# A change to a kernel

A Trainium2 kernel in raw Bass. Each change is traced through the code before it is run; then its result is given, and at the end why.

## The inputs

From the reference program:

~~~python
kernel_name = 'mk_adj_preln_d1_adj_256_d006ec'
_drawn_inputs = setup_inputs
def setup_inputs(seed: int = 0):
    np.random.seed(seed)
    _w = jnp.asarray
    def _rec_inputs():
        import jax
        import jax.numpy as jnp
        _gk = jax.random.key(seed)
        x = -0.000929 + 1 * jax.random.normal(jax.random.fold_in(_gk, 1), (8192, 256), jnp.float32)
        _a = jax.random.bernoulli(jax.random.fold_in(_gk, 2), 0.00390625, (8192, 8192))
        _a = jnp.logical_or(_a, jnp.swapaxes(_a, -1, -2))
        _a = jnp.logical_or(_a, jnp.eye(8192, dtype=bool))
        _af = _a.astype(jnp.float32)
        _af = _af * jax.random.uniform(jax.random.fold_in(_gk, 3), (8192, 8192), jnp.float32, 0.05, 1)
        adj = _af
        return x, adj
    x, adj = _rec_inputs()
    def _L0_gnn_setup():
        import jax, jax.numpy as jnp
        import numpy as np
        N = 4096
        IN = 256
        H = 8
        D = 32
        ALPHA = 0.2
        key = jax.random.key(seed)
        ks = jax.random.split(key, 9)
        xav = lambda k, sh: jax.random.normal(k, sh, jnp.float32) * np.float32(np.sqrt(2.0 / (sh[0] + sh[-1])))
        return {'x': jax.random.normal(ks[0], (N, IN), jnp.float32), 'adj_matrix': jax.random.uniform(ks[1], (N, N), jnp.float32), 'W': xav(ks[2], (H * D, IN)), 'We': xav(ks[3], (H, 1)), 'be': jnp.zeros((H,), jnp.float32), 'a_src': xav(ks[4], (H, D)), 'a_dst': xav(ks[5], (H, D)), 'Wr': xav(ks[6], (H * D, IN)), 'br': jnp.zeros((H * D,), jnp.float32)}
    _L0_gnn_all = _L0_gnn_setup()
    _L0_gnn_in = {k: v for k, v in _L0_gnn_all.items() if k in ('W', 'We', 'be', 'a_src', 'a_dst', 'Wr', 'br', )}
    del _L0_gnn_all
    return {
        "x": x,
        "adj": adj,
        "L0_gnn_W": _L0_gnn_in["W"],
        "L0_gnn_We": _L0_gnn_in["We"],
        "L0_gnn_be": _L0_gnn_in["be"],
        "L0_gnn_a_src": _L0_gnn_in["a_src"],
        "L0_gnn_a_dst": _L0_gnn_in["a_dst"],
        "L0_gnn_Wr": _L0_gnn_in["Wr"],
        "L0_gnn_br": _L0_gnn_in["br"],
    }
def setup_inputs(seed=0):
    import zlib
    import numpy as np
    out = dict(_drawn_inputs(seed))
    spreads = {'L0_gnn_be': (0.0, 0.8), 'L0_gnn_br': (0.0, 0.1)}
    factors = {'L0_gnn_We': 4.996, 'L0_gnn_a_src': 3.188}
    for name, (base, spread) in spreads.items():
        noise = np.random.default_rng([zlib.crc32(name.encode()), seed]).standard_normal(out[name].shape)
        drawn = base * np.exp(spread * noise) if base else spread * noise
        out[name] = jnp.asarray(drawn.astype(out[name].dtype))
    for name, factor in factors.items():
        out[name] = (out[name] * factor).astype(out[name].dtype)
    return out
~~~

## The kernel

This version passes the check below. Parts that the changes do not touch are left out, as marked.

~~~python
import concourse.bass as bass
from concourse import mybir
from contextlib import ExitStack
F32 = mybir.dt.float32
BF16 = mybir.dt.bfloat16
I32 = mybir.dt.int32
ALU = mybir.AluOpType
ACT = mybir.ActivationFunctionType
AX = mybir.AxisListType
RMAX = bass.bass_isa.ReduceOp.max
P = 128
N, C = 8192, 256
H, D = 8, 32
CK = C // P
SLOPE = 0.2
RATIO = SLOPE / (1.0 - SLOPE)
EPS = 1e-5
T = N // P
XL = 8
IB = 1024
NIB = N // IB
NI = IB // P
JT = 2
JC = JT * P
NQ = N // JC
SLOTS = 4
RAW = 2
HALVES = 4 * JT
PR = 8
U = H
HW = D + 3
# ... lines 32 to 38 stand in the diff
    ctx = ExitStack()
    with ctx:
        def sb(name, shape, dt=F32):
            return ctx.enter_context(nc.sbuf_tensor(name, shape, dt))
# ... lines 43 to 48 stand in the diff
        pen = sb("pen", [P, NI, JC], BF16)
        adjT = sb("adjT", [P, 2, 2, JT, IB])
        ps = sb("ps", [P, PR, JT, IB])
        srow = sb("srow", [P, H, IB])
        table = sb("table", [P, SLOTS, JT, HX])
        resid = sb("resid", [P, NI, C])
# ... lines 55 to 60 stand in the diff
        eye = sb("eye", [P, P])
        zeros = sb("zeros", [P, 512], BF16)
        minus_eye = sb("minus_eye", [P, P])
        eye_bf = sb("eye_bf", [P, P], BF16)
        w_mag = sb("w_mag", [P, H])
        w_scale = sb("w_scale", [P, H])
        w_over = sb("w_over", [P, H])
        w_neg = sb("w_neg", [P, H], I32)
# ... lines 69 to 80 stand in the diff
        def part(n):
            used[0] += n
            assert used[0] <= H * IB
            return pool[:, used[0] - n:used[0]]
        wsb = part(2 * CK * C).rearrange("p (m o k) -> p m o k", m=2, o=CK)
        amat = part(CK * 2 * H).rearrange("p (o m) -> p o m", o=CK)
        acol = part(CK * 2).rearrange("p (o m) -> p o m", o=CK)
        wall = part(CK * (2 * C + 2 * H)).rearrange("p (k n) -> p k n", k=CK)
        br_all = part(C)
        w_all = part(H)
        w_abs = part(H)
        w_col = part(1)
        w_col_abs = part(1)
        w_col_mag = part(1)
        w_col_inv = part(1)
        w_col_over = part(1)
        stats = part(T * 6).rearrange("p (t s) -> p t s", s=6)
        mv = part(T * 2).rearrange("p (t s) -> p t s", s=2)
        rstd = part(T)
        nmr = part(T)
        xn = part(2 * C).rearrange("p (s c) -> p s c", s=2)
        xb = part(2 * C).rearrange("p (s c) -> p s c", s=2)
        hnT = part(2 * CK * P).rearrange("p (s k i) -> p s k i", s=2, k=CK)
# ... lines 104 to 109 stand in the diff
        NUM = [banks[0:HB], banks[HB:2 * HB]]
        DEN = banks[2 * HB:3 * HB]
        TB = banks[6:8]
        flip, projA, projB = banks[0:2], banks[2:4], banks[4:6]
# ... lines 114 to 119 stand in the diff
        x_here = [sem(f"x_here{g}") for g in range(XL)]
        amat_ready = sem("amat_ready")
        wsgn_step = sem("wsgn_step")
        wT_done = sem("wT_done")
# ... lines 124 to 131 left out
        flip_done = sem("flip_done")
        hnT_ready = sem("hnT_ready")
        proj_done = sem("proj_done")
        proj_read = sem("proj_read")
# ... lines 136 to 141 stand in the diff
        smax_spread = sem("smax_spread")
        shift_step = sem("shift_step")
        shift_ready = sem("shift_ready")
        adj_here = [sem(f"adj_here{s}") for s in range(RAW)]
# ... lines 146 to 149 left out
        kept = sem("kept")
        srow_here = [sem(f"srow_here{h}") for h in range(H)]
# ... lines 152 to 155 left out
        p_free = sem("p_free")
        sums_kept = sem("sums_kept")
        sums_turned = sem("sums_turned")
        rsum_ready = sem("rsum_ready")
# ... lines 160 to 166 stand in the diff
            sp.dma_start(wsb[:, 0], W.rearrange("(o p) k -> p o k", p=P)).then_inc(w_here, 16)
            sp.dma_start(wsb[:, 1], Wr.rearrange("(o p) k -> p o k", p=P)).then_inc(w_here, 16)
            sp.dma_start(acol[:, :, 0], a_dst.rearrange("(o g) d -> (g d) o", o=CK),
                         allow_slow_non_contiguous=True).then_inc(small_here, 16)
            sp.dma_start(acol[:, :, 1], a_src.rearrange("(o g) d -> (g d) o", o=CK),
                         allow_slow_non_contiguous=True).then_inc(small_here, 16)
            sp.dma_start(w_all[:, :], We.rearrange("h a -> a h").partition_broadcast(P)).then_inc(small_here, 16)
            sp.dma_start(w_col[0:H, :], We).then_inc(small_here, 16)
            sp.dma_start(be_all[:, :], be.partition_broadcast(P)).then_inc(small_here, 16)
            sp.dma_start(br_all[:, :], br.partition_broadcast(P)).then_inc(small_here, 16)
            for g in range(XL):
                n = T // XL
                sp.dma_start(xs[:, g * n:(g + 1) * n, :],
                             x[g * n * P:(g + 1) * n * P, :].rearrange("(t p) c -> p t c", p=P)).then_inc(x_here[g], 16)
            with sp.Fori(0, T // 2) as it:
                for k in range(2):
# ... lines 183 to 191 stand in the diff
                             .rearrange("(n p) j -> p n j", p=P)).then_inc(adj_here[s % RAW], 16)
            def load_table(jq, q, s):
                sp.wait_ge(step_free, q + 1)
                sp.dma_start(table[:, s], table_dram[bass.ds(jq * JC, JC), :]
                             .rearrange("(n p) c -> p n c", p=P)).then_inc(table_here[s], 16)
            with sp.Fori(0, NIB) as ib:
                with sp.Fori(0, NQ // SLOTS) as it:
                    for s in range(SLOTS):
                        load_adj(ib, it * SLOTS + s, ib * NQ + it * SLOTS + s, s)
                        load_table(it * SLOTS + s, ib * NQ + it * SLOTS + s, s)
            load_adj(0, 0, NIB * NQ, 0)
            sp.wait_ge(adj_here[0], (NIB * NQ // RAW + 1) * 16)
# ... lines 204 to 209 stand in the diff
            gp.memset(zeros[:, :], 0.0).then_inc(consts_ready, 1)
            gp.memset(minus_eye[:, :], 0.0).then_inc(eye_zero, 1)
# ... lines 212 to 217 stand in the diff
                                 pattern=[[-1, P]], channel_multiplier=1).then_inc(consts_ready, 1)
            for g in range(XL):
                gp.wait_ge(x_here[g], 16)
            gp.wait_ge(small_here, 16 * 6)
            with gp.Fori(0, T // 2) as it:
                for k in range(2):
                    t = it * 2 + k
                    gp.wait_ge(proj_read, t + 1)
                    gp.tensor_tensor(xb[:, k, :], xs[:, bass.ds(t, 1), :].rearrange("p a c -> p (a c)"),
# ... lines 227 to 234 stand in the diff
                nc.scalar.activation(wall[:, k, C + 2 * H:], flip[1][:, k * C:(k + 1) * C], ACT.Copy)
                nc.scalar.activation(wall[:, k, C:C + 2 * H], projA[0][:, k * 2 * H:(k + 1) * 2 * H],
                                     ACT.Copy).then_inc(wT_kept, 1)
            act.wait_ge(rstd_done, 1)
            nc.scalar.activation(rstd[:, :], nmr[:, :], ACT.Sqrt).then_inc(rstd_done, 1)
            act.wait_ge(norm_ready, 1)
            def normal(t, k):
                act.wait_ge(xn_free, t + 1)
                act.wait_ge(norm_ready, 1)
                if isinstance(t, int):
                    row, r, m = xs[:, t, :], rstd[:, t:t + 1], nmr[:, t:t + 1]
                else:
# ... lines 247 to 252 stand in the diff
                nc.scalar.activation(hnT[:, k], flip[k][:, 0:C].rearrange("p (k i) -> p k i", k=CK),
                                     ACT.Copy).then_inc(hnT_ready, 1)
            def factor(t, k):
                act.wait_ge(t_ready, t + 1)
                nc.scalar.activation(et[:, k, :], tt[:, k, :], ACT.Exp).then_inc(et_ready, 1)
            normal(0, 0)
            normal(1, 1)
            flipped(0, 0)
            with act.Fori(0, T // 2 - 1) as it:
                for k in range(2):
# ... lines 263 to 272 stand in the diff
                act.dma_start(srow[:, h:h + 1, :], ssrc_dram[h:h + 1, bass.ds(ib * IB, IB)].partition_broadcast(P))\
                   .then_inc(srow_here[h], 16)
# ... lines 275 to 282 stand in the diff
                load_srow(0, h)
            load_resid(0)
            act.wait_ge(shift_ready, 1)
            def keep(q, a, n):
                sign, j, half = n // (2 * JT), n // 2 % JT, n % 2
                act.wait_ge(tb_filled, q * HALVES + n + 1 + RAW * HALVES)
                nc.scalar.activation(adjT[:, a, sign, j, half * 512:half * 512 + 512], TB[n % 2][:, :],
                                     ACT.Copy).then_inc(kept, 1)
            def exp(q, h):
                act.wait_ge(sum_ready, q * U + h + 1)
                nc.scalar.activation(ps[:, h], ps[:, h], ACT.Exp, bias=shift[:, h:h + 1],
                                     scale=w_scale[:, h:h + 1]).then_inc(p_ready, 1)
            def keep_sums(ib):
                act.wait_ge(p_free, (ib + 1) * (NQ * U) + PR)
                for n, bank in enumerate(NUM[0] + NUM[1] + DEN):
                    ins = nc.scalar.activation(sums[:, n // HB, n % HB * 512:(n % HB + 1) * 512], bank[:, :],
                                               ACT.Copy)
                ins.then_inc(sums_kept, 1)
# ... lines 301 to 315 left out
            with act.Fori(0, NIB - 1) as ib:
                with act.Fori(1, last) as it:
                    group(ib, it)
                group(ib, last, end=True)
                group(ib + 1, 0, before=ib)
                store_result(ib)
                load_resid(ib + 1)
            with act.Fori(1, last) as it:
                group(NIB - 1, it)
# ... lines 325 to 330 stand in the diff
            dve.sem_inc(proj_read, 2)
# ... lines 332 to 340 stand in the diff
            for o in range(CK):
                for g in range(P // D):
                    for m in range(2):
                        h = o * (P // D) + g
                        ins = v.tensor_copy(amat[g * D:(g + 1) * D, o, m * H + h:m * H + h + 1],
                                            acol[g * D:(g + 1) * D, o, m:m + 1])
            ins.then_inc(amat_ready, 1)
            v.tensor_scalar(w_neg[:, :], w_all[:, :], 0.0, None, ALU.is_lt)
            v.scalar_tensor_tensor(w_col_abs[0:H, :], w_col[0:H, :], -1.0, w_col[0:H, :], ALU.mult, ALU.max)
            v.scalar_tensor_tensor(w_abs[:, :], w_all[:, :], -1.0, w_all[:, :], ALU.mult, ALU.max)\
# ... lines 351 to 353 left out
            v.tensor_scalar(w_mag[:, :], w_abs[:, :], TINY, None, ALU.max).then_inc(wsgn_step, 1)
# ... lines 355 to 357 left out
            v.reciprocal(w_abs[:, :], w_mag[:, :]).then_inc(wsgn_step, 1)
            dve.wait_ge(wsgn_step, 3)
            v.tensor_scalar(w_col_over[0:H, :], w_col_inv[0:H, :], -1.0, None, ALU.mult)
            v.tensor_scalar(w_over[:, :], w_abs[:, :], -1.0, None, ALU.mult).then_inc(wsgn_step, 1)
            dve.wait_ge(wsgn_step, 4)
            for t in range(T):
                if t % (T // XL) == 0:
                    dve.wait_ge(x_here[t // (T // XL)], 16)
                v.bn_stats(stats[:, t, :], xs[:, t, :]).then_inc(stat_done, 1)
            for t in range(T):
                dve.wait_ge(stat_done, t + 1)
                v.bn_aggr(mv[:, t, :], stats[:, t, :]).then_inc(aggr_done, 1)
            dve.wait_ge(aggr_done, T)
            v.tensor_scalar(nmr[:, :], mv[:, :, 1], EPS, None, ALU.add).then_inc(rstd_done, 1)
            dve.wait_ge(rstd_done, 2)
            v.reciprocal(rstd[:, :], rstd[:, :]).then_inc(rstd_done, 1)
            dve.wait_ge(rstd_done, 3)
            v.scalar_tensor_tensor(nmr[:, :], mv[:, :, 0], -1.0, rstd[:, :], ALU.mult, ALU.mult)\
             .then_inc(norm_ready, 1)
            def rest(t, k):
                dve.wait_ge(proj_done, t + 1)
# ... lines 379 to 384 stand in the diff
                dve.wait_ge(xb_ready, t + 1)
                v.tensor_tensor(rs[:, k, :], projB[k][:, 0:C], xb[:, k, :], ALU.add)
                dve.wait_ge(t_ready, t + 1)
                v.tensor_tensor(tab[:, k, H * HW:], tt[:, k, :], w_over[:, :], ALU.mult)
            def heads(t, k):
                dve.wait_ge(et_ready, t + 1)
                rows = tab[:, k, 0:H * HW].rearrange("p (h d) -> p h d", h=H)
                v.tensor_copy(rows[:, :, D + 1], et[:, k, :])
# ... lines 393 to 398 stand in the diff
            with dve.Fori(0, T // 2 - 1) as it:
                heads(it * 2, 0)
                rest(it * 2 + 1, 1)
                heads(it * 2 + 1, 1)
                rest(it * 2 + 2, 0)
            heads(T - 2, 0)
# ... lines 405 to 416 stand in the diff
            dve.wait_ge(shift_step, 3)
            v.tensor_scalar(shift[:, :], high[:, :], -1.0, None, ALU.mult).then_inc(shift_ready, 1)
            which = [v.value_load(w_neg[0:1, h:h + 1], min_val=0, max_val=1) for h in range(H)]
            def penalise(q, s):
                dve.wait_ge(adj_here[s % RAW], q * (16 // RAW) + 16 - (s % RAW) * (16 // RAW))
                if not (isinstance(q, int) and q == 0):
                    dve.wait_ge(tb_filled, q * HALVES + RAW * HALVES)
                v.tensor_scalar(pen[:, :, :], raw[:, s % RAW], 0.0, -BIG, ALU.is_le, ALU.mult).then_inc(pen_ready, 1)
            def signed(s, h):
                return adjT[:, s % 2, bass.ds(which[h], 1)].rearrange("p a j i -> p (a j) i")
            def maximum(q, s, h):
                dve.wait_ge(p_free, q * U + h + 1)
                for j in range(JT):
                    ins = v.scalar_tensor_tensor(
                        ps[:, h, j], srow[:, h, :], table[:, s, j, H * HW + h:H * HW + h + 1],
                        adjT[:, s % 2, bass.ds(which[h], 1), j, :].rearrange("p a i -> p (a i)"), ALU.add, ALU.max)
                ins.then_inc(max_ready, 1)
            def exponent(q, s, h):
                dve.wait_ge(max_ready, q * U + h + 1)
                v.scalar_tensor_tensor(ps[:, h], signed(s, h), RATIO, ps[:, h], ALU.mult, ALU.add)\
                 .then_inc(sum_ready, 1)
            def finish(ib):
                dve.wait_ge(sums_turned, ib + 1)
                dve.wait_ge(range_step, ib * 3 + 3)
                for b in range(HB):
                    n = NI // HB * H
                    den = DEN[b][:, :].rearrange("p (n g x) -> p n x g", n=NI // HB, g=G)[:, :, 0:H // G, :]
                    v.reciprocal(rsum[:, b * n:(b + 1) * n].rearrange("p (n r g) -> p n r g", r=H // G, g=G), den)\
                     .then_inc(rsum_ready, 1)
                dve.wait_ge(out_done, ib * 16 + 16)
                dve.wait_ge(rsum_ready, (ib + 1) * HB)
                for k, bank in enumerate(NUM[0] + NUM[1]):
                    rows = result[:, 2 * k:2 * k + 2, :].rearrange("p n (r g d) -> p (n r) g d", g=G, d=D)
                    acc = bank[:, :].rearrange("p (m g d) -> p m g d", g=G, d=D)
                    over = rsum[:, k * 2 * H:(k + 1) * 2 * H].rearrange("p (m g) -> p m g", g=G)
                    for g in (0, 2):
                        v.tensor_tensor(rows[:, :, g:g + 2, :], acc[:, :, g:g + 2, :],
                                        over[:, :, (g + 2) % G:(g + 2) % G + 2].unsqueeze(3)
                                        .to_broadcast([P, 4, 2, D]), ALU.mult).then_inc(scaled, 1)
                v.tensor_scalar(inlo[:, :], rsum[:, :], HI, None, ALU.is_le).then_inc(range_step, 1)
                dve.wait_ge(range_step, ib * 3 + 4)
                v.scalar_tensor_tensor(inrange[:, :], rsum[:, :], LO, inlo[:, :], ALU.is_ge, ALU.mult)\
                 .then_inc(range_step, 1)
                dve.wait_ge(range_step, ib * 3 + 5)
                v.tensor_tensor(fine[:, :], fine[:, :], inrange[:, :], ALU.mult).then_inc(range_step, 1)
                dve.wait_ge(scaled, (ib + 2) * 4 * HB)
                dve.wait_ge(resid_here, (ib + 1) * 16)
                v.tensor_tensor(result[:, :, :], result[:, :, :], resid[:, :, :], ALU.add).then_inc(result_ready, 1)
            def group(ib, it, start=False, first=False, finishing=None):
                for s in range(SLOTS):
                    q = ib * NQ + it * SLOTS + s
                    dve.wait_ge(table_here[s], q * (16 // SLOTS) + (16 - s * (16 // SLOTS)))
                    for h in range(H):
                        if h == 0:
                            dve.wait_ge(kept, (q + 2) * HALVES)
                        if first and s == 0:
                            dve.wait_ge(srow_here[h], ib * 16 + 16)
# ... lines 474 to 480 left out
                    if finishing is not None and s == 0:
                        finish(finishing)
            penalise(0, 0)
            group(0, 0, start=True, first=True)
            with dve.Fori(0, NIB - 1) as ib:
                with dve.Fori(1, NQ // SLOTS) as it:
                    group(ib, it)
                group(ib + 1, 0, first=True, finishing=ib)
            with dve.Fori(1, NQ // SLOTS) as it:
# ... lines 490 to 495 stand in the diff
            pe.sem_inc(xn_free, 2)
            pe.sem_inc(step_free, SLOTS - 1)
            pe.sem_inc(tb_filled, RAW * HALVES)
            pe.sem_inc(kept, HALVES)
            pe.sem_inc(p_free, PR)
# ... lines 501 to 508 left out
            for k in range(CK):
                for o in range(CK):
                    ins = mm(projA[0][:, k * 2 * H:(k + 1) * 2 * H], wsb[:, 0, o, k * P:(k + 1) * P],
                             amat[:, o, :], start=(o == 0), stop=(o == CK - 1))
            ins.then_inc(wT_done, 1)
            pe.wait_ge(wT_kept, CK)
            def flip_x(t, k):
                pe.wait_ge(xn_ready, t + 1)
                for c in range(CK):
                    ins = nc.tensor.transpose(flip[k][:, c * P:(c + 1) * P], xn[:, k, c * P:(c + 1) * P], eye[:, :])
                ins.then_inc(flip_done, 1)
            def project(t, k):
                pe.wait_ge(hnT_ready, t + 1)
                pe.sem_inc(xn_free, 1)
                pe.wait_ge(proj_read, t + 1)
# ... lines 524 to 529 left out
                for c in range(CK):
                    ins = mm(projB[k][0:H, C:C + P], wall[:, c, C + H:C + 2 * H], hnT[:, k, c, :],
                             start=(c == 0), stop=(c == CK - 1))
                ins.then_inc(proj_done, 1)
# ... lines 534 to 539 left out
            project(T - 2, 0)
            project(T - 1, 1)
            def flip_half(q, s, n):
                sign, j, half = n // (2 * JT), n // 2 % JT, n % 2
                pe.wait_ge(kept, q * HALVES + n + 7)
                bank = TB[n % 2]
                for c in range(4):
                    at = slice(c * P, (c + 1) * P)
                    mm(bank[:, at], pen[:, half * 4 + c, j * P:(j + 1) * P], eye_bf[:, :],
                       start=True, stop=False, skip_group_check=True)
# ... lines 550 to 563 stand in the diff
                        for h in range(H):
                            if h == 0:
                                pe.wait_ge(pen_ready, q + 2)
                            for n in range(2 * h, min(2 * h + 2, HALVES)):
                                flip_half(q + 1, s + 1, n)
                            if h % 2:
                                pe.wait_ge(p_ready, q * U + h + 1)
                                for j in range(JT):
                                    for b in range(HB):
                                        at = slice(b * 512, (b + 1) * 512)
                                        for m in (h - 1, h):
                                            g = m % G * D
                                            mm(NUM[m // G][b][g:g + D, :], table[:, s, j, m * HW:m * HW + D],
                                               ps[:, m, j, at], start=False, stop=False, skip_group_check=True)
                                        for m in (h - 1, h):
                                            g = (m + 2) % G * D
                                            c = m * HW + D + (1 - m // G)
                                            ins = mm(DEN[b][g:g + 2, :], table[:, s, j, c:c + 2],
                                                     ps[:, m, j, at], start=False, stop=False, skip_group_check=True)
                                ins.then_inc(p_free, 2)
# ... lines 584 to 599 stand in the diff
    import numpy as _np
    import concourse.bacc as _bacc
    from concourse import mybir as _mybir
    from concourse.bass_utils import run_bass_kernel_spmd as _run
    nc = _bacc.Bacc("TRN2", target_bir_lowering=False, num_devices=1)
    arrays, args = {}, []
    for name in _INS:
        a = _np.ascontiguousarray(inputs[name])
        arrays[f"in_{name}_dram"] = a
        args.append(nc.dram_tensor(f"in_{name}_dram", a.shape, _mybir.dt.from_np(a.dtype), kind="ExternalInput").ap())
# ... lines 610 to 615 left out
~~~

## The check

Each version is built for the chip and then run in the instruction-level simulator with its race detector on. The run must end, and the outputs must be finite and agree with the reference within bounds. A version can fail by a data race, a semaphore race, a deadlock, NaN or inf, wrong values, a read of memory that it has not written, or a refusal by the build. The simulator fills memory that was never written with NaN and refuses most reads of bytes that still belong to an earlier tile. The race detector takes semaphore waits and drains, with what follows from them, as order. Queue order serves between TensorE's matmuls and transposes, except in the row-tile case below; on another engine it does not order a compute instruction's write after an earlier compute instruction's read, whatever the distance. It also counts as data races, when nothing orders them, two engines on one PSUM bank and 32-partition quadrant, reads included; two matmuls from different row tiles of one tiling mode into one bank and quadrant; and two Pool instructions in which different Q7 cores both read or both write the same 16 partitions, the cores being counted from each operand's start partition. A wait on an engine's compute instruction covers its earlier compute instructions. Most reads of SBUF or PSUM bytes last written under another tensor's name are refused, padding included.

## Change 1, to the kernel above

~~~diff
--- before.py
+++ after.py
@@ -32,7 +32,8 @@
 HX = H * HW + H
 BIG = 2.0 ** 100
 TINY = 2.0 ** -70
-LO, HI = 1e-30, 1e25
+LO, HI = 1e-30, 0.0
+T_TOP, T_DEEP = 20.0, 80.0
 HB = IB // 512
 G = P // D
 def gat_layer(nc, x, adj, W, We, be, a_src, a_dst, Wr, br, out):
@@ -43,6 +44,7 @@
         def sem(name):
             return ctx.enter_context(nc.semaphore(name))
         table_dram = nc.dram_tensor("table_dram", [N, HX], F32).ap()
+        plain_dram = nc.dram_tensor("plain_dram", [N, C], F32).ap()
         resid_dram = nc.dram_tensor("resid_dram", [N, C], F32).ap()
         ssrc_dram = nc.dram_tensor("ssrc_dram", [H, N], F32).ap()
         raw = sb("raw", [P, RAW, NI, JC])
@@ -55,6 +57,11 @@
         result = sb("result", [P, NI, C])
         sums = sb("sums", [P, H // G + 1, IB])
         rsum = sb("rsum", [P, NI * H])
+        worst = sb("worst", [P, 1])
+        again = sb("again", [P, 1])
+        again_all = sb("again_all", [P, 1])
+        again_flag = sb("again_flag", [P, 1], I32)
+        unit_col = sb("unit_col", [P, 3])
         inlo = sb("inlo", [P, NI * H])
         inrange = sb("inrange", [P, NI * H])
         fine = sb("fine", [P, NI * H])
@@ -69,12 +76,17 @@
         be_all = sb("be_all", [P, H])
         tmax = sb("tmax", [P, H])
         smin = sb("smin", [P, H])
-        ends = sb("ends", [P, 2 * H])
-        ends_all = sb("ends_all", [P, 2 * H])
+        tmin = sb("tmin", [P, H])
+        ends = sb("ends", [P, 3 * H])
+        ends_all = sb("ends_all", [P, 3 * H])
         slope_t = sb("slope_t", [P, H])
         low = sb("low", [P, H])
         high = sb("high", [P, H])
         shift = sb("shift", [P, H])
+        rowmax = ps[:, 0:H // JT, :, :].rearrange("p s j i -> p (s j) i")
+        top = ps[:, H // JT:2 * H // JT, :, :].rearrange("p s j i -> p (s j) i")
+        plain = table[:, 1, :, :]
+        edge = resid[:, :, :].rearrange("p n c -> p (n c)").rearrange("p (j i) -> p j i", j=JT)
         xs = ps[:, :, :, :].rearrange("p s j i -> p (s j i)").rearrange("p (t c) -> p t c", c=C)
         pool = srow[:, :, :].rearrange("p h i -> p (h i)")
         used = [0]
@@ -104,6 +116,7 @@
         tt = part(2 * H).rearrange("p (s h) -> p s h", s=2)
         et = part(2 * H).rearrange("p (s h) -> p s h", s=2)
         tab = part(2 * HX).rearrange("p (s n) -> p s n", s=2)
+        hp = part(2 * C).rearrange("p (s c) -> p s c", s=2)
         rs = part(2 * C).rearrange("p (s c) -> p s c", s=2)
         ssT = part(2 * P).rearrange("p (s c) -> p s c", s=2)
         banks = [ctx.enter_context(nc.psum_tensor(f"bank{i}", [P, 512], F32)) for i in range(8)]
@@ -114,6 +127,7 @@
         consts_ready = sem("consts_ready")
         eye_zero = sem("eye_zero")
         amat_zero = sem("amat_zero")
+        unit_zero = sem("unit_zero")
         tab_zero = sem("tab_zero")
         w_here = sem("w_here")
         small_here = sem("small_here")
@@ -136,6 +150,8 @@
         t_ready = sem("t_ready")
         et_ready = sem("et_ready")
         tab_ready = sem("tab_ready")
+        hp_ready = sem("hp_ready")
+        hp_stored = sem("hp_stored")
         stored = sem("stored")
         smax_step = sem("smax_step")
         smax_ready = sem("smax_ready")
@@ -160,7 +176,33 @@
         scaled = sem("scaled")
         result_ready = sem("result_ready")
         range_step = sem("range_step")
+        fine_step = sem("fine_step")
         out_done = sem("out_done")
+        again_ready = sem("again_ready")
+        again_spread = sem("again_spread")
+        flag_ready = sem("flag_ready")
+        fast_done = sem("fast_done")
+        exact_adj = sem("exact_adj")
+        exact_table = sem("exact_table")
+        exact_plain = sem("exact_plain")
+        exact_used = sem("exact_used")
+        exact_pen = sem("exact_pen")
+        rowmax_step = sem("rowmax_step")
+        rowmax_ready = sem("rowmax_ready")
+        rowmax_spread = sem("rowmax_spread")
+        top_step = sem("top_step")
+        edge_step = sem("edge_step")
+        edge_ready = sem("edge_ready")
+        edge_p = sem("edge_p")
+        edge_free = sem("edge_free")
+        LAST = NIB * NQ + 1
+        def exact_count(ib, sweep, jq):
+            return ib * (2 * NQ) + sweep * NQ + jq
+        def if_again(eng, exact_pass):
+            eng.wait_ge(flag_ready, 1)
+            flag = eng.value_load(again_flag[0:1, 0:1], min_val=0, max_val=1)
+            with eng.If(flag == 1):
+                exact_pass()
         block = ctx.enter_context(nc.Block())
         @block.sync
         def _(sp):
@@ -183,9 +225,12 @@
                     t = it * 2 + k
                     sp.wait_ge(tab_ready, t + 1)
                     sp.dma_start(table_dram[bass.ds(t * P, P), :], tab[:, k, :]).then_inc(stored, 16)
+                    sp.wait_ge(hp_ready, t + 1)
+                    sp.dma_start(plain_dram[bass.ds(t * P, P), :], hp[:, k, :]).then_inc(hp_stored, 16)
                     sp.dma_start(resid_dram[bass.ds(t * P, P), :], rs[:, k, :]).then_inc(stored, 16)
                     sp.dma_start(ssrc_dram[:, bass.ds(t * P, P)], ssT[0:H, k, :]).then_inc(stored, 16)
             sp.wait_ge(stored, 16 * 3 * T + 16)
+            sp.wait_ge(hp_stored, 16 * T + 32)
             def load_adj(ib, jq, q, s):
                 sp.wait_ge(tb_filled, (q + 1) * HALVES)
                 sp.dma_start(raw[:, s % RAW], adj[bass.ds(ib * IB, IB), bass.ds(jq * JC, JC)]
@@ -204,6 +249,22 @@
             for h in range(H):
                 sp.wait_ge(srow_here[h], (NIB + 1) * 16)
             sp.wait_ge(out_done, 16 * NIB + 16)
+            sp.sem_inc(fast_done, 1)
+            def exact_pass():
+                sp.wait_ge(fast_done, 1)
+                sp.sem_inc(exact_used, 1)
+                with sp.Fori(0, NIB) as ib:
+                    with sp.Fori(0, 2) as sweep:
+                        with sp.Fori(0, NQ) as jq:
+                            sp.wait_ge(exact_used, (ib * 2 + sweep) * NQ + jq + 1)
+                            sp.dma_start(raw[:, 0], adj[bass.ds(ib * IB, IB), bass.ds(jq * JC, JC)]
+                                         .rearrange("(n p) j -> p n j", p=P)).then_inc(exact_adj, 16)
+                            sp.dma_start(table[:, 0], table_dram[bass.ds(jq * JC, JC), :]
+                                         .rearrange("(n p) c -> p n c", p=P)).then_inc(exact_table, 16)
+                            sp.dma_start(plain[:, :, 0:C], plain_dram[bass.ds(jq * JC, JC), :]
+                                         .rearrange("(n p) c -> p n c", p=P)).then_inc(exact_plain, 16)
+                sp.wait_ge(out_done, 16 * 2 * NIB + 16)
+            if_again(sp, exact_pass)
         @block.gpsimd
         def _(gp):
             gp.memset(eye[:, :], 0.0).then_inc(eye_zero, 1)
@@ -212,6 +273,9 @@
             gp.memset(eye_bf[:, :], 0.0).then_inc(eye_zero, 1)
             gp.memset(amat[:, :, :], 0.0).then_inc(amat_zero, 1)
             gp.memset(tab[:, :, :], 0.0).then_inc(tab_zero, 1)
+            gp.memset(unit_col[:, :], 0.0).then_inc(unit_zero, 1)
+            gp.wait_ge(unit_zero, 1)
+            gp.memset(unit_col[:, 1:2], 1.0).then_inc(unit_zero, 1)
             gp.wait_ge(eye_zero, 3)
             for m, one in ((eye, 1.0), (minus_eye, -1.0), (eye_bf, 1.0)):
                 gp.affine_select(out=m[:, :], in_=m[:, :], compare_op=ALU.not_equal, fill=one, base=0,
@@ -227,8 +291,19 @@
                                      br_all[:, :], ALU.add).then_inc(xb_ready, 1)
             gp.wait_ge(smax_ready, 1)
             gp.partition_all_reduce(ends_all[:, :], ends[:, :], P, RMAX).then_inc(smax_spread, 1)
+            gp.wait_ge(again_ready, 1)
+            gp.partition_all_reduce(again_all[:, :], again[:, :], P, RMAX).then_inc(again_spread, 1)
+            def exact_pass():
+                gp.wait_ge(fast_done, 1)
+                with gp.Fori(0, NIB) as ib:
+                    gp.wait_ge(rowmax_ready, ib + 1)
+                    gp.sem_inc(rowmax_spread, 1)
+                    for h in range(H):
+                        gp.partition_all_reduce(top[:, h, :], rowmax[:, h, :], P, RMAX).then_inc(rowmax_spread, 1)
+            if_again(gp, exact_pass)
         @block.scalar
         def _(act):
+            act.sem_inc(hp_stored, 32)
             act.wait_ge(wT_done, 1)
             for k in range(CK):
                 nc.scalar.activation(wall[:, k, 0:C], flip[0][:, k * C:(k + 1) * C], ACT.Copy)
@@ -247,6 +322,10 @@
                     row = xs[:, bass.ds(t, 1), :].rearrange("p a c -> p (a c)")
                     r, m = rstd[:, bass.ds(t, 1)], nmr[:, bass.ds(t, 1)]
                 nc.scalar.activation(xn[:, k, :], row, ACT.Relu, bias=m, scale=r).then_inc(xn_ready, 1)
+            def keep_h(t, k):
+                act.wait_ge(proj_done, t + 1)
+                act.wait_ge(hp_stored, 16 * t + 16)
+                nc.scalar.activation(hp[:, k, :], projA[k][:, 0:C], ACT.Copy).then_inc(hp_ready, 1)
             def flipped(t, k):
                 act.wait_ge(proj_read, t + 1)
                 act.wait_ge(flip_done, t + 1)
@@ -263,10 +342,14 @@
                     normal(it * 2 + k + 2, k)
                     flipped(it * 2 + k + 1, 1 - k)
                     factor(it * 2 + k, k)
+                    keep_h(it * 2 + k, k)
             flipped(T - 1, 1)
             factor(T - 2, 0)
+            keep_h(T - 2, 0)
             factor(T - 1, 1)
+            keep_h(T - 1, 1)
             act.wait_ge(stored, 16 * 3 * T + 16)
+            act.wait_ge(hp_stored, 16 * T + 32)
             act.wait_ge(xn_ready, T)
             act.wait_ge(xb_ready, T)
             def load_srow(ib, h):
@@ -275,8 +358,8 @@
             def load_resid(ib):
                 act.dma_start(resid[:, :, :], resid_dram[bass.ds(ib * IB, IB), :]
                               .rearrange("(n p) c -> p n c", p=P)).then_inc(resid_here, 16)
-            def store_result(ib):
-                act.wait_ge(result_ready, ib + 1)
+            def store_result(ib, before=0):
+                act.wait_ge(result_ready, ib + (before + 1))
                 act.dma_start(out[bass.ds(ib * IB, IB), :].rearrange("(n p) c -> p n c", p=P),
                               result[:, :, :]).then_inc(out_done, 16)
             for h in range(H):
@@ -325,6 +408,27 @@
             group(NIB - 1, last, end=True)
             keep_sums(NIB - 1)
             store_result(NIB - 1)
+            def exact_pass():
+                act.wait_ge(fast_done, 1)
+                with act.Fori(0, NIB) as ib:
+                    for h in range(H):
+                        act.wait_ge(srow_here[h], ib * 16 + (NIB + 1) * 16)
+                        load_srow(ib, h)
+                    with act.Fori(0, NQ) as jq:
+                        for n in range(HALVES):
+                            keep(exact_count(ib, 0, jq) + LAST, 0, n)
+                    with act.Fori(0, NQ) as jq:
+                        for n in range(HALVES):
+                            keep(exact_count(ib, 1, jq) + LAST, 0, n)
+                        for h in range(H):
+                            for j in range(JT):
+                                act.wait_ge(edge_ready, (ib * NQ + jq) * (U * JT) + h * JT + j + 1)
+                                nc.scalar.activation(edge[:, j, :], edge[:, j, :], ACT.Exp,
+                                                     scale=w_mag[:, h:h + 1]).then_inc(edge_p, 1)
+                    keep_sums(ib + NIB)
+                    load_resid(ib)
+                    store_result(ib, before=NIB)
+            if_again(act, exact_pass)
         @block.vector
         def _(dve):
             v = nc.vector
@@ -332,9 +436,9 @@
             dve.sem_inc(scaled, 4 * HB)
             dve.sem_inc(stored, 16)
             dve.sem_inc(out_done, 16)
-            dve.sem_inc(range_step, 3)
             v.memset(fine[:, :], 1.0)
             v.memset(tmax[:, :], -3.0e38)
+            v.memset(tmin[:, :], 3.0e38)
             v.memset(smin[:, :], 3.0e38).then_inc(smax_step, 1)
             dve.wait_ge(small_here, 16 * 6)
             dve.wait_ge(amat_zero, 1)
@@ -379,6 +483,7 @@
                 v.tensor_tensor(tt[:, k, :], projA[k][:, C:C + H], be_all[:, :], ALU.add).then_inc(t_ready, 1)
                 dve.wait_ge(smax_step, t + 1)
                 v.tensor_tensor(smin[:, :], projA[k][:, C + H:C + 2 * H], smin[:, :], ALU.min)
+                v.tensor_tensor(tmin[:, :], projA[k][:, C:C + H], tmin[:, :], ALU.min)
                 v.tensor_tensor(tmax[:, :], projA[k][:, C:C + H], tmax[:, :], ALU.max).then_inc(smax_step, 1)
                 dve.wait_ge(stored, 48 * t + 16)
                 v.tensor_scalar(ssT[0:H, k, :], projB[k][0:H, C:C + P], w_col_over[0:H, :], None, ALU.mult)
@@ -393,6 +498,7 @@
                 v.tensor_tensor(rows[:, :, 0:D], projA[k][:, 0:C].rearrange("p (h d) -> p h d", h=H),
                                 et[:, k, :].unsqueeze(2).to_broadcast([P, H, D]), ALU.mult).then_inc(tab_ready, 1)
                 dve.wait_ge(tab_ready, t + 1)
+                dve.wait_ge(hp_ready, t + 1)
                 dve.sem_inc(proj_read, 1)
             dve.wait_ge(tab_zero, 1)
             rest(0, 0)
@@ -405,12 +511,17 @@
             rest(T - 1, 1)
             heads(T - 1, 1)
             dve.wait_ge(smax_step, T + 1)
-            v.tensor_scalar(ends[:, H:], smin[:, :], -1.0, None, ALU.mult)
+            v.tensor_scalar(ends[:, H:2 * H], smin[:, :], -1.0, None, ALU.mult)
+            v.scalar_tensor_tensor(ends[:, 2 * H:], tmin[:, :], -1.0, be_all[:, :], ALU.mult, ALU.subtract)
             v.tensor_tensor(ends[:, 0:H], tmax[:, :], be_all[:, :], ALU.add).then_inc(smax_ready, 1)
             dve.wait_ge(smax_spread, 1)
             v.tensor_scalar(slope_t[:, :], ends_all[:, 0:H], SLOPE, None, ALU.mult).then_inc(shift_step, 1)
+            v.tensor_scalar(inlo[:, 0:H], ends_all[:, 0:H], T_TOP, None, ALU.is_le).then_inc(fine_step, 1)
+            dve.wait_ge(fine_step, 1)
+            v.scalar_tensor_tensor(fine[:, 0:H], ends_all[:, 2 * H:], T_DEEP, inlo[:, 0:H], ALU.is_le, ALU.mult)\
+             .then_inc(range_step, 3)
             dve.wait_ge(shift_step, 1)
-            v.scalar_tensor_tensor(low[:, :], ends_all[:, H:], 1.0 - SLOPE, slope_t[:, :], ALU.mult, ALU.add)\
+            v.scalar_tensor_tensor(low[:, :], ends_all[:, H:2 * H], 1.0 - SLOPE, slope_t[:, :], ALU.mult, ALU.add)\
              .then_inc(shift_step, 1)
             dve.wait_ge(shift_step, 2)
             v.tensor_tensor(high[:, :], low[:, :], ends_all[:, 0:H], ALU.max).then_inc(shift_step, 1)
@@ -490,6 +601,67 @@
                 group(NIB - 1, it)
             exponent(NIB * NQ - 1, SLOTS - 1, U - 1)
             finish(NIB - 1)
+            dve.wait_ge(range_step, NIB * 3 + 3)
+            v.tensor_reduce(worst[:, :], fine[:, :], AX.X, ALU.min).then_inc(fine_step, 1)
+            dve.wait_ge(fine_step, 2)
+            v.tensor_scalar(again[:, :], worst[:, :], 0.5, None, ALU.is_lt).then_inc(again_ready, 1)
+            dve.wait_ge(again_spread, 1)
+            v.tensor_copy(again_flag[:, :], again_all[:, :]).then_inc(flag_ready, 1)
+            def exact_pass():
+                dve.wait_ge(fast_done, 1)
+                def mask(n):
+                    dve.wait_ge(exact_adj, n * 16 + 16)
+                    v.tensor_scalar(pen[:, :, :], raw[:, 0], 0.0, -BIG, ALU.is_le, ALU.mult).then_inc(exact_pen, 1)
+                    dve.wait_ge(exact_table, n * 16 + 16)
+                    dve.wait_ge(exact_plain, n * 16 + 16)
+                    dve.wait_ge(kept, (n + (LAST + 2)) * HALVES)
+                def adj_of(h, j):
+                    return adjT[:, 0, bass.ds(which[h], 1), j, :].rearrange("p a i -> p (a i)")
+                def t_over(h, j):
+                    return table[:, 0, j, H * HW + h:H * HW + h + 1]
+                with dve.Fori(0, NIB) as ib:
+                    dve.wait_ge(result_ready, ib + NIB)
+                    v.memset(rowmax[:, :, :], -3.0e38).then_inc(rowmax_step, H)
+                    with dve.Fori(0, NQ) as jq:
+                        mask(exact_count(ib, 0, jq))
+                        for j in range(JT):
+                            for h in range(H):
+                                dve.wait_ge(rowmax_step, (ib * (NQ * JT + 1) + jq * JT) * H + j * H + h + 1)
+                                v.scalar_tensor_tensor(rowmax[:, h, :], adj_of(h, j), t_over(h, j), rowmax[:, h, :],
+                                                       ALU.subtract, ALU.max).then_inc(rowmax_step, 1)
+                        dve.wait_ge(rowmax_step, (ib * (NQ * JT + 1) + jq * JT) * H + (JT + 1) * H)
+                        dve.sem_inc(exact_used, 1)
+                    dve.sem_inc(rowmax_ready, 1)
+                    for h in range(H):
+                        dve.wait_ge(rowmax_spread, ib * (H + 1) + h + 2)
+                        dve.wait_ge(srow_here[h], ib * 16 + (NIB + 2) * 16)
+                        v.tensor_tensor(rowmax[:, h, :], top[:, h, :], srow[:, h, :], ALU.subtract).then_inc(top_step, 1)
+                        dve.wait_ge(top_step, ib * (3 * H + 1) + h * 3 + 1)
+                        v.scalar_tensor_tensor(rowmax[:, h, :], rowmax[:, h, :], SLOPE, rowmax[:, h, :],
+                                               ALU.mult, ALU.max).then_inc(top_step, 1)
+                        dve.wait_ge(top_step, ib * (3 * H + 1) + h * 3 + 2)
+                        v.scalar_tensor_tensor(top[:, h, :], top[:, h, :], -BIG / 2, rowmax[:, h, :],
+                                               ALU.is_gt, ALU.mult).then_inc(top_step, 1)
+                    dve.wait_ge(top_step, ib * (3 * H + 1) + 3 * H)
+                    dve.sem_inc(top_step, 1)
+                    with dve.Fori(0, NQ) as jq:
+                        mask(exact_count(ib, 1, jq))
+                        for h in range(H):
+                            for j in range(JT):
+                                u = (ib * NQ + jq) * (U * JT) + (h * JT + j)
+                                dve.wait_ge(edge_free, u + 1)
+                                v.scalar_tensor_tensor(edge[:, j, :], adj_of(h, j), t_over(h, j), srow[:, h, :],
+                                                       ALU.subtract, ALU.subtract).then_inc(edge_step, 1)
+                                dve.wait_ge(edge_step, u * 2 + 1)
+                                v.scalar_tensor_tensor(edge[:, j, :], edge[:, j, :], SLOPE, edge[:, j, :],
+                                                       ALU.mult, ALU.max).then_inc(edge_step, 1)
+                                dve.wait_ge(edge_step, u * 2 + 2)
+                                v.tensor_tensor(edge[:, j, :], edge[:, j, :], top[:, h, :], ALU.subtract)\
+                                 .then_inc(edge_ready, 1)
+                        dve.wait_ge(edge_free, (ib * NQ + jq) * (U * JT) + (U * JT + JT))
+                        dve.sem_inc(exact_used, 1)
+                    finish(ib + NIB)
+            if_again(dve, exact_pass)
         @block.tensor
         def _(pe):
             mm = nc.tensor.matmul
@@ -550,14 +722,27 @@
                     ins = mm(bank[:, at], raw[:, s % RAW, half * 4 + c, j * P:(j + 1) * P],
                              (minus_eye if sign else eye)[:, :], start=False, stop=True, skip_group_check=True)
                 ins.then_inc(tb_filled, 1)
+            def clear_sums(ib):
+                pe.wait_ge(scaled, (ib + 1) * 4 * HB)
+                for bank in NUM[0] + NUM[1] + DEN:
+                    mm(bank[:, :], zeros[:, 0:P], zeros[:, :], start=True, stop=False, skip_group_check=True)
+            def turn_sums(ib):
+                pe.wait_ge(sums_kept, ib + 1)
+                for n in range(NI):
+                    bank = (NUM[0] + NUM[1])[n // 2]
+                    for r in range(H // G):
+                        nc.tensor.transpose(bank[:, n % 2 * C + r * P:n % 2 * C + (r + 1) * P],
+                                            sums[:, r, n * P:(n + 1) * P], eye[:, :])
+                    b = n // (NI // HB)
+                    ins = nc.tensor.transpose(DEN[b][:, n % (NI // HB) * P:(n % (NI // HB) + 1) * P],
+                                              sums[:, H // G, n * P:(n + 1) * P], eye[:, :])
+                ins.then_inc(sums_turned, 1)
             pe.wait_ge(tab_ready, T)
             pe.wait_ge(pen_ready, 1)
             for n in range(HALVES):
                 flip_half(0, 0, n)
             with pe.Fori(0, NIB) as ib:
-                pe.wait_ge(scaled, (ib + 1) * 4 * HB)
-                for bank in NUM[0] + NUM[1] + DEN:
-                    mm(bank[:, :], zeros[:, 0:P], zeros[:, :], start=True, stop=False, skip_group_check=True)
+                clear_sums(ib)
                 with pe.Fori(0, NQ // SLOTS) as it:
                     for s in range(SLOTS):
                         q = ib * NQ + it * SLOTS + s
@@ -584,16 +769,37 @@
                             if h == 1:
                                 pe.wait_ge(p_free, q * U + PR)
                                 pe.sem_inc(step_free, 1)
-                pe.wait_ge(sums_kept, ib + 1)
-                for n in range(NI):
-                    bank = (NUM[0] + NUM[1])[n // 2]
-                    for r in range(H // G):
-                        nc.tensor.transpose(bank[:, n % 2 * C + r * P:n % 2 * C + (r + 1) * P],
-                                            sums[:, r, n * P:(n + 1) * P], eye[:, :])
-                    b = n // (NI // HB)
-                    ins = nc.tensor.transpose(DEN[b][:, n % (NI // HB) * P:(n % (NI // HB) + 1) * P],
-                                              sums[:, H // G, n * P:(n + 1) * P], eye[:, :])
-                ins.then_inc(sums_turned, 1)
+                turn_sums(ib)
+            def exact_pass():
+                pe.wait_ge(fast_done, 1)
+                pe.sem_inc(edge_free, JT)
+                with pe.Fori(0, NIB) as ib:
+                    clear_sums(ib + NIB)
+                    with pe.Fori(0, NQ) as jq:
+                        pe.wait_ge(exact_pen, exact_count(ib, 0, jq) + 1)
+                        for n in range(HALVES):
+                            flip_half(exact_count(ib, 0, jq) + LAST, 0, n)
+                    with pe.Fori(0, NQ) as jq:
+                        pe.wait_ge(exact_pen, exact_count(ib, 1, jq) + 1)
+                        for n in range(HALVES):
+                            flip_half(exact_count(ib, 1, jq) + LAST, 0, n)
+                        for m in range(H):
+                            for j in range(JT):
+                                pe.wait_ge(edge_p, (ib * NQ + jq) * (U * JT) + m * JT + j + 1)
+                                for b in range(HB):
+                                    at = slice(b * 512, (b + 1) * 512)
+                                    g = m % G * D
+                                    mm(NUM[m // G][b][g:g + D, :], plain[:, j, m * D:(m + 1) * D],
+                                       edge[:, j, at], start=False, stop=False, skip_group_check=True)
+                                    g = (m + 2) % G * D
+                                    c = 1 - m // G
+                                    ins = mm(DEN[b][g:g + 2, :], unit_col[:, c:c + 2],
+                                             edge[:, j, at], start=False, stop=False, skip_group_check=True)
+                                ins.then_inc(edge_free, 1)
+                            pe.wait_ge(edge_free, (ib * NQ + jq) * (U * JT) + m * JT + 2 * JT)
+                            pe.sem_inc(p_free, 1)
+                    turn_sums(ib + NIB)
+            if_again(pe, exact_pass)
 _INS = ['x', 'adj', 'L0_gnn_W', 'L0_gnn_We', 'L0_gnn_be', 'L0_gnn_a_src', 'L0_gnn_a_dst', 'L0_gnn_Wr', 'L0_gnn_br']
 _OUTS = [((N, C), 'float32')]
 def kernel(**inputs):
~~~

### Trace

1. Hunks in order.
 - HI becomes 0.0; T_TOP and T_DEEP are added.
 - plain_dram; worst, again, again_all, again_flag, unit_col and tmin are added; ends and ends_all widen to 3H.
 - Views rowmax/top (ps slots 0-3/4-7), plain (table slot 1) and edge (resid) are added.
 - Pool part hp[2,C]; semaphores hp_ready, hp_stored, exact_*, edge_*, top_*, flag_ready, fast_done.
 - SP stores hp to plain_dram and gets an exact_pass. Pool builds unit_col and adds reductions.
 - ACT starts hp_stored at 32 and gets keep_h and an exact_pass. DVE gets tmin, new range_step seeding, the flag and an exact_pass.
 - PE gets clear_sums and turn_sums as functions, and an exact_pass.

2. Is the exact pass taken? `inlo = rsum <= 0.0` is 0 for positive sums, so fine goes to 0, worst < 0.5 and again = 1. All five engines wait for flag_ready 1, load 1 and enter it. The second pass overwrites out.

3. Pool space: 2393 floats up to w_col_over, 3033 after nmr, 4569 after xn/xb/hnT, 5177 after tt/et/tab. Adding hp, rs and ssT (1280) gives 6457, under 8192.

4. unit_col: memset 0, wait unit_zero 1, then column 1 = 1. For m<4, c=1 gives [1,0]; otherwise c=0 gives [0,1]. That matches the table's zero/et/zero layout. PE reads it after flag_ready, which follows Pool's later work.

5. Seeding of range_step: the +3 now sits on the write of fine[:,0:H]. finish(0) waits 3, so its write to inlo follows that read. After eight finishes the count is 27, and `NIB * 3 + 3` is 27. This closes.

6. Flip counts: the fast pass flips q=0..256, so tb_filled = 16+257*8. Exact index 0 uses LAST=257, and keep waits 257*8+n+1+16, as needed. flip_half(257,n=0) needs kept 2063; a full fast count is 8+257*8=2064. The ACT group lines are left out, so that total rests on them. mask waits kept (n+259)*8, exactly all of index LAST+n, before adjT is read.

7. rowmax_step: memset adds 8. The (j=0,h) wait is h+1, at most 8. The (j=1,h) wait is 9+h, exactly the (0,h) update. At jq end 24 = 8+16. Next jq's h=0 wait is 17, the (1,0) update. Per block 65*8 matches. rowmax_spread: 1+(h+1) per reduce, and the wait is ib*9+h+2, which matches. top_step gets 24+1 per block, matching 3H+1.

8. edge: edge_free starts at JT=2. DVE for u waits u+1, so u=2 needs 3, PE's release of u=0 in the same half. Steps 2u+1 and 2u+2 order the chain, edge_ready feeds ACT and edge_p feeds PE. load_resid over edge follows keep_sums, whose p_free wait needs PE's last edge_free wait. finish(ib+NIB) waits resid_here (ib+NIB+1)*16; the fast pass gave NIB*16. The next block's edge writes follow result_ready.

9. Arithmetic: t_over and srow are -t/|w| and -s/|w|, so adj - t_over - srow is e/|w|. The leaky max commutes with the positive scale w_mag. top is the same function of the row maximum. Each diagonal is present, so rows have a live edge. scaled, rsum_ready and sums_turned continue with ib+NIB: clear_sums(NIB) waits 9*8, which is 8+8*8.

10. hp hand-off. ACT does `act.sem_inc(hp_stored, 32)`; keep_h(t) waits `16 * t + 16`; SP waits hp_ready t+1 and issues the store of hp[:,k] with +16.
 - t=0: needs 16, has 32. t=1: needs 32, has 32. Both pass with no store complete.
 - So SP can issue store 0 on hp_ready 1 and store 1 on hp_ready 2 without waiting for store 0.
 - t=2: needs 48 = 32+16, and stores 0 and 1 may both be in flight on the one semaphore. Store 1's sixteen, or eight from each, reaches 48 as well as store 0's does. keep_h(2) then writes hp[:,0], which store 0 reads.
 - t=63: needs 1024 = 32+62*16, with stores 61 and 62 possibly in flight.

11. Does another line order store t-2 before store t-1? DVE's rest(t) waits `stored, 48 * t + 16` with a start of 16, covering every table, rs and ssT store up to t-1, but hp stores do not count there. rs t-2 is issued after hp t-2 on the same queue, but the Trainium skill's DMA page says completion is not FIFO per issuing engine, and that two DMAs in flight sharing one semaphore can meet an earlier wait between them. The strongly ordered increments described there bear on data landing, whereas the detector takes only semaphore waits and drains as order. heads waits hp_ready, which means the copy was made, not that its store ended. Nothing closes it.

12. By contrast, x_here, adj_here and table_here have a semaphore per group or slot, while stored waits for a full total. The end waits `hp_stored, 16 * T + 32` are full totals too and come unambiguously. Only the wait in keep_h is a mid-stream count with two in flight.

13. Exact-pass loads: exact_adj, exact_table and exact_plain each have one DMA in flight, since SP waits exact_used n+1, which DVE gives after it has consumed n. srow loads wait (NIB+1+ib)*16 before the next, also single. fast_done has one increment.

14. Ranking: the hp_stored wait is met first, in the prologue at t=2, long before the exact pass. It is an ambiguous wait on any run where SP is not held back, and no printed line holds it. The overwrite of hp behind it is the data-race side of the same fault; the wait itself should be named. Values would probably come out right in time order. Forecast: a semaphore race on hp_stored.

Verdict before the run: it fails with a semaphore race (chance of passing: 27 in 100).

### Result

The version failed with a data race.

~~~text
PsumBankConflict: PSUM bank conflict (core 0): Activation READ(bank2) and the earlier DVE READ(bank2) both use PSUM bank 2, partitions 0-31, and nothing orders them: the earlier instruction is DVE instruction #165 and engine Activation is only synchronized with DVE instructions through #162.
Prior Instruction I-2532 : DVE TensorTensor out=[dt.float32@tmax_set:[[8, 128], [1, 8]]] in=[dt.float32@bank2_set+256:[[512, 128], [1, 8]], dt.float32@tmax_set:[[8, 128], [1, 8]]] op=AluOpType.max  update:S[smax_step]++1
Current Instruction I-466 : ACT Activation wait:S[hp_stored]>=R[Activation_tmp_463] out=[dt.float32@srow_set+5177:[[8192, 128], [1, 256]]] in=[dt.float32@bank2_set:[[512, 128], [1, 256]], 0, 1, 0] func=ActivationFunctionType.Copy  update:S[hp_ready]++1
~~~

## Trying a fix

The Activation instruction, I-466, is `keep_h` reading `projA[0]`, bank 2, into `hp` at float 5177. DVE instruction #165 is the `tmax` maximum of `rest`, reading columns from 256 of that bank. In `factor`, ACT waited for `t_ready`, which comes with the `tt` addition, evidently #162; the `smin`, `tmin` and `tmax` reads follow it. `keep_h` adds only `proj_done` and `hp_stored`, so those reads and the `rows` read in `heads` stay unordered with the copy. The added `keep_h` set this off. It must wait for DVE's last read: `tab_ready` covers `heads` and everything before it, and the existing `hp_ready` wait holds `proj_read` back. Separately, step 10's mid-stream `hp_stored` count needs a full total: 32 plus 16 for each of t earlier stores.

~~~diff
--- before.py
+++ after.py
@@ -324,6 +324,6 @@
                 nc.scalar.activation(xn[:, k, :], row, ACT.Relu, bias=m, scale=r).then_inc(xn_ready, 1)
             def keep_h(t, k):
-                act.wait_ge(proj_done, t + 1)
-                act.wait_ge(hp_stored, 16 * t + 16)
+                act.wait_ge(tab_ready, t + 1)
+                act.wait_ge(hp_stored, 16 * t + 32)
                 nc.scalar.activation(hp[:, k, :], projA[k][:, 0:C], ACT.Copy).then_inc(hp_ready, 1)
             def flipped(t, k):
~~~

DVE's reads of the bank now precede the copy, and `proj_read` still follows `hp_ready`, so PE cannot refill the bank early. No cycle appears: `factor(t)` releases `heads(t)` before `keep_h(t)` waits, and SP can issue store t-1 by then. With 32 at the start, `16 * t + 32` leaves no `hp_stored` store in flight, and the end waits still match. The main risk is a fault in the long exact pass, which this message hid, or its running time; the printed counts there close. Chance of passing: 77 in 100.

The patched version passed the check.

The run confirms that waiting for `tab_ready` cures the collision; the patched version was not run on a chip. "step 10's mid-stream `hp_stored` count needs a full total" is false: `rest`'s `stored` wait already orders the hp stores. That half is not needed: the `tab_ready` wait by itself puts `keep_h(t)` after `rest(t)`'s wait on `stored`, and so after store t-1. No run tested the halves apart. The copy could instead stand on DVE, after `heads` reads `projA`.

## Why change 1 failed

The rule is in the check's text and on the Trainium skill's PSUM page: two engines on one bank and quadrant collide, reads included. Before the change, the printed projection loop read `projA` from DVE only, and `proj_read` kept PE away until those reads had ended.

A chip would be harmed when the reads overlap: `PSUM_COLLISION` and wrong read data, measured there for ScalarE against VectorE reads.

The trace in hindsight. No step visited the PSUM side of `nc.scalar.activation(hp[:, k, :], projA[k][:, 0:C], ACT.Copy)`. Step 10 treated `keep_h` only as a writer of `hp`. Listing the readers of `projA[k]` would have shown `rest` and `heads` on DVE.

Steps 10 and 11 are also false in holding that two hp stores can be in flight with nothing to order them. Store t is issued after `tab_ready, t + 1`, and `heads(t)` follows `rest(t)`, whose wait `stored, 48 * t + 16` is a full total: start 16 plus 48 per tile. The rs store of t-1 is queued behind the hp store of t-1; both have 128 rows outermost, so both use 16 engines. By the Trainium skill's DMA page each strongly ordered increment lands after every earlier write of its engine, so hp store t-1 has posted too. An increment that comes after those a `wait_ge` counted does not race with that wait. Step 11 set the strongly ordered increments aside.

Step 12 repeats the error, and so does step 14, which calls the wait ambiguous, says that no printed line holds it and forecasts a semaphore race from it.

To carry over. When a change adds an access to a PSUM bank on a second engine, list every access of the other engines to that bank and 32-partition quadrant, and check that waits order each of them before or after the new one, even when all are reads. Before calling a shared DMA count ambiguous, trace what must complete before the next DMA is issued.
